# A change to a kernel

A Trainium2 kernel in raw Bass. Each change is traced through the code before it is run; then its result is given, and at the end why.

## The inputs

The reference program's inputs, by name, type and shape:

~~~text
L0_attn_x: float32 [2, 1024, 128]
L0_attn_W_q: float32 [128, 128]
L0_attn_W_k: float32 [128, 128]
L0_attn_W_v: float32 [128, 128]
L0_attn_W_o: float32 [128, 128]
L0_ffn_ln_gamma: float32 [128]
L0_ffn_ln_beta: float32 [128]
L0_ffn_fc1_q: int32 [128, 512]
L0_ffn_fc1_scales: float32 [1, 512]
L0_ffn_fc1_bias: float32 [512]
L0_ffn_fc2_q: int32 [512, 128]
L0_ffn_fc2_scales: float32 [4, 128]
L0_ffn_fc2_bias: float32 [128]
L1_attn_ln_gamma: float32 [128]
L1_attn_ln_beta: float32 [128]
L1_attn_Wq: float32 [128, 128]
L1_attn_bq: float32 [128]
L1_attn_Wk: float32 [128, 128]
L1_attn_bk: float32 [128]
L1_attn_Wv: float32 [128, 128]
L1_attn_bv: float32 [128]
L1_attn_Wo: float32 [128, 128]
L1_attn_bo: float32 [128]
L1_attn_mu: float32 [1, 1, 1, 1]
L1_ffn_w_gate: int32 [384, 128]
L1_ffn_w_up: int32 [384, 128]
L1_ffn_w_down: int32 [128, 384]
L2_attn_norm1_g: float32 [128]
L2_attn_norm1_b: float32 [128]
L2_attn_qkv_w: float32 [384, 128]
L2_attn_proj_w: float32 [128, 128]
L2_attn_proj_b: float32 [128]
L2_attn_norm2_g: float32 [128]
L2_attn_norm2_b: float32 [128]
L2_attn_fc1_w: float32 [512, 128]
L2_attn_fc1_b: float32 [512]
L2_attn_fc2_w: float32 [128, 512]
L2_attn_fc2_b: float32 [128]
L2_ffn_gate_w: float32 [16, 128]
L2_ffn_gate_bias: float32 [16]
L2_ffn_gate_proj: float32 [16, 176, 128]
L2_ffn_up_proj: float32 [16, 176, 128]
L2_ffn_down_proj: float32 [16, 128, 176]
L2_ffn_shared_gate_w: float32 [352, 128]
L2_ffn_shared_up_w: float32 [352, 128]
L2_ffn_shared_down_w: float32 [128, 352]
L3_attn_Wq: float32 [128, 128]
L3_attn_bq: float32 [128]
L3_attn_Wk: float32 [128, 128]
L3_attn_bk: float32 [128]
L3_attn_Wv: float32 [128, 128]
L3_attn_bv: float32 [128]
L3_attn_Wo: float32 [128, 128]
L3_attn_bo: float32 [128]
L3_ffn_Wr: float32 [128, 8]
L3_ffn_br: float32 [8]
L3_ffn_W1: float32 [8, 128, 512]
L3_ffn_b1: float32 [8, 512]
L3_ffn_W2: float32 [8, 512, 128]
L3_ffn_b2: float32 [8, 128]
~~~

## The kernel

This version passes the check below. Parts that the changes do not touch are left out, as marked.

~~~python
import concourse.bass as bass
from concourse import mybir
from contextlib import ExitStack
F32 = mybir.dt.float32
BF16 = mybir.dt.bfloat16
F32R = mybir.dt.float32r
I32 = mybir.dt.int32
ALU = mybir.AluOpType
ACT = mybir.ActivationFunctionType
AX = mybir.AxisListType
P = 128
D = 128
B = 2
S = 1024
TOK = B * S
NT = TOK // P
CH = 512
NC = TOK // CH
TPC = CH // P
H = 16
HD = D // H
HG = 4
NG = B * H // HG
KT = S // P
QH = S // CH
VC = 16
TERMS = 6
ROWS = TERMS * HD
SHIFT = 3
SHIFT0 = 2
Q_PART = (0, 0, 0, 1, 1, 2)
K_PART = (0, 1, 2, 0, 1, 0)
BF16_BIG = 0xF180
BF16_ONE = 0x3F80
SCORE_SCALE = float(HD) ** -0.5
# ... lines 36 to 40 left out
NARENA = 32768
# ... lines 42 to 48 left out
WM = dict(q0=0, qs0=1, k0=2, ks0=3, v0=4, o0=5, q1=6, k1=7, v1=8, o1=9, q2=10, kv2=11, p2=13,
          q3=14, kv3=15, o3=17)
NW = 18
def sandwich(nc, x, w, cols, rows, rope, fc1q, fc2q, s2row, l1int, l2fc, r2w, r2b, moe2, moe2sel,
             r3w, r3b, moe3a, moe3b, consts, out):
    ctx = ExitStack()
    with ctx:
# ... lines 56 to 62 left out
        with nc.sbuf_tensor("SHARED", [P, NARENA + TOK], F32) as shared:
            pass
        ROUNDED = [(a, b, sb(f"ROUNDED{a}", [P, b - a], F32R)) for a, b in zip(PIECES, PIECES[1:])]
        ARENA, hT = shared[:, 0:NARENA], shared[:, NARENA:NARENA + TOK]
        QS_ALL = sb("QS", [P, 2, 2, S], BF16)
        QS = [QS_ALL[:, i] for i in range(2)]
        KS_ALL = sb("KS", [P, 2, 2, S], BF16)
# ... lines 70 to 81 left out
        W = sb("W", [P, NW, D])
# ... lines 83 to 96 left out
        PS = ctx.enter_context(nc.psum_tensor("PS", [P, 8 * CH], F32))
        def bank(i, a=0, b=CH):
            return PS[:, i * CH + a:i * CH + b]
# ... lines 100 to 106 left out
        def chunk(buf, c):
            if isinstance(c, int):
                return buf[:, c * CH:(c + 1) * CH]
            return buf[:, bass.ds(c * CH, CH)]
# ... lines 111 to 120 left out
        COS = arena(6144, S)
        SIN = arena(6144 + S, S)
        PARTS = ARENA[:, 24576:24576 + 6144].bitcast(BF16).rearrange("p (m t n) -> p m t n", m=2, t=3)
        Q0 = [ARENA[:, 8192 + S * i:8192 + S * i + S].bitcast(BF16).rearrange("p (a n) -> p a n", a=2)
              for i in range(3)]
        K0 = [ARENA[:, 8192 + S * i:8192 + S * i + S].bitcast(BF16).rearrange("p (a n) -> p a n", a=2)
              for i in range(3, 6)]
        K0_ALL = ARENA[:, 8192 + 3 * S:8192 + 6 * S].bitcast(BF16)
        TA = arena(14336, CH)
        TB = arena(14336 + CH, CH)
        QF = [arena(30720, CH), arena(30720 + CH, CH)]
        qx = nc.dram_tensor("qx", (B * H, ROWS, S), BF16, kind="Internal").ap()
        kx = nc.dram_tensor("kx", (B * H, ROWS, S), BF16, kind="Internal").ap()
        mx = nc.dram_tensor("mx", (2, SHIFT0 * HG * KT, P), BF16, kind="Internal").ap()
        x_in = [sem(f"x_in{c}") for c in range(NC)]
        w_in = sem("w_in")
        c_in = sem("c_in")
        rope_in = sem("rope_in")
        cbase = sem("cbase")
        v_own = sem("v_own")
# ... lines 141 to 147 left out
        h_ready = sem("h_ready")
# ... lines 149 to 151 left out
        class Own:
            def __init__(self, eng, s):
                self.eng, self.s, self.n = eng, s, 0
# ... lines 155 to 157 left out
            def wait(self):
                self.eng.wait_ge(self.s, self.n)
            def link(self, ins):
                self.mark(ins)
                self.wait()
        class Edge:
# ... lines 164 to 186 left out
            def wait_y(self, eng, c):
                eng.wait_ge(self.y, c + 1 if self.inner else self.n_y(c))
# ... lines 189 to 201 left out
        def dve_y(dve, own, e, c):
            e.wait_y(dve, c)
            if e.add is not None:
                own.wait()
                own.link(dve.scalar_tensor_tensor(out=chunk(XH, c), in0=bank(e.y_at[c]), scalar=e.add,
                                                  in1=chunk(XH, c), op0=ALU.mult, op1=ALU.add))
            dve_stats(dve, own, STY, MVY[:, e.slot], e.y_tile, c).then_inc(y_var, 1)
        def dve_x(dve, own, e, c):
            if e.norm_y:
                dve.wait_ge(y_root, e.n_y(c))
                for t in tiles(c):
                    ins = dve.scalar_tensor_tensor(out=tile(X, t), in0=e.y_tile(t), scalar=RSY[:, e.slot, t:t + 1],
                                                   in1=tile(X, t), op0=ALU.mult, op1=ALU.add)
                ins.then_inc(x_sum, 1)
                dve.wait_ge(x_sum, e.n_y(c))
            elif e.inner:
                e.wait_y(dve, c)
                own.link(dve.tensor_tensor(chunk(XH, c), chunk(XH, c), bank(e.y_at[c]), ALU.add))
# ... lines 220 to 223 left out
        def dve_keep(dve, own, e, c):
            dve.wait_ge(k_root, e.n_keep(c))
            for t in tiles(c):
                ins = dve.tensor_scalar(tile(XH, t), tile(X, t), MVX[:, t, 0:1], RSK[:, t:t + 1],
                                        ALU.subtract, ALU.mult)
            own.mark(ins)
        def dve_shift(dve, own, c):
            own.link(dve.tensor_tensor(SHP[:, :, :], MVY[:, :, four(c), 0].rearrange("p e t -> p t e"),
                                       RSY[:, :, four(c)].rearrange("p e t -> p t e"), ALU.mult))
            own.link(dve.tensor_reduce(out=SHT[:, four(c)], in_=SHP[:, :, :], axis=AX.X, op=ALU.add))
            x3 = chunk(X, c).rearrange("p (t d) -> p t d", d=D)
            dve.tensor_tensor(x3, x3, SHT[:, four(c)].unsqueeze(2).broadcast_to([P, TPC, D]), ALU.subtract)\
               .then_inc(x_done, 1)
        def dve_edge(dve, own, e):
            for s in range(NC + 2):
                if e.norm_y and s < NC:
                    dve_y(dve, own, e, s)
                if 0 <= s - 1 < NC:
                    dve_x(dve, own, e, s - 1)
                if e.keep and 0 <= s - 2 < NC:
                    dve_keep(dve, own, e, s - 2)
        def pool_y(own, e, c):
            pool, k = own.eng, four(c)
            pool.wait_ge(y_var, e.n_y(c))
            own.link(pool.tensor_scalar(VEY[:, k], MVY[:, e.slot, k, 1], 1.0, EPS, ALU.mult, ALU.add))
            pool.tensor_tensor(RSY[:, e.slot, k], VEY[:, k], ROOT[:, k], ALU.pow).then_inc(y_root, 1)
        def pool_x(own, e, c):
            pool, k = own.eng, four(c)
            a, b = (1.0, EPS) if e.eps2 is None else (1.0 + EPS2[e.eps2], EPS * EPS2[e.eps2])
            pool.wait_ge(x_var, e.n_x(c))
            own.mark(pool.tensor_scalar(NMX[:, k], MVX[:, k, 0], -1.0, None, ALU.mult))
            own.link(pool.tensor_scalar(VEX[:, k], MVX[:, k, 1], a, b, ALU.mult, ALU.add))
            own.link(pool.tensor_tensor(RSX[:, k], VEX[:, k], ROOT[:, k], ALU.pow))
            if e.pool_apply:
                for t in tiles(c):
                    ins = pool.tensor_scalar(tile(XN, t), tile(e.stream(), t), NMX[:, t:t + 1], RSX[:, t:t + 1],
                                             ALU.add, ALU.mult)
                ins.then_inc(xn_ready, 1)
            else:
                pool.tensor_tensor(NBX[:, k], NMX[:, k], RSX[:, k], ALU.mult).then_inc(x_scale, 1)
            if e.keep:
                own.link(pool.tensor_scalar(VEK[:, k], MVX[:, k, 1], 1.0, EPS, ALU.mult, ALU.add))
# ... lines 266 to 278 left out
        def act_turned(act, e, c):
            act.wait_ge(xt_ready, e.n_x(c))
            src = bank(e.t_at[c])
            if e.split:
                act.activation(chunk(XH, c), src, ACT.Copy)
                ins = act.activation(chunk(hR, c), src, ACT.Copy)
            elif e.bias is None:
                ins = act.activation(chunk(hT, c), src, ACT.Copy)
            else:
                ins = act.activation(chunk(hT, c), src, ACT.Identity, scale=e.scale, bias=e.bias)
            ins.then_inc(h_ready, 1)
# ... lines 290 to 295 left out
        def pe_turn_x(pe, e, c):
            pe.wait_ge(xn_ready, e.n_x(c))
            for t in tiles(c):
                ins = pe.transpose(bank(e.t_at[c], t % TPC * D, t % TPC * D + D), tile(XN, t), ident[:, :])
            ins.then_inc(xt_ready, 1)
        def pe_edge(pe, e, then=lambda c: None):
            for c in range(NC):
                pe_turn_x(pe, e, c)
                if c:
                    then(c - 1)
            then(NC - 1)
        A = {}
# ... lines 308 to 310 left out
        COMMON = "proj qf rope part0 res part1 part2 vt vall q_wr ld0 ld1 vg o_sb aT aTs "
# ... lines 312 to 320 left out
                return buf[:, g * 256 + a:g * 256 + b]
            return buf[:, bass.ds(g * 256 + a, b - a)]
        def group_place(g, qh):
            v = AT[:, :].rearrange("p (b a i g e) -> p b a g i e", b=B, a=QH, i=TPC, g=HG)
            if isinstance(g, int):
                w = v[:, g // HG, qh, g % HG]
            else:
                w = v[:, bass.ds(g // HG, 1), qh, bass.ds(g % HG, 1)].rearrange("p b g i e -> p (b g i) e")
            return w.rearrange("p i (h d) -> p i h d", h=HG)
        def pe_values(pe, L, n_h, vbias):
            pe.wait_ge(h_ready, n_h)
            if vbias is not None:
                pe.wait_ge(cbase, NBASE)
            for t in range(NT):
                dst = PS[:, 4 * CH + t * D:4 * CH + (t + 1) * D]
                ins = pe.matmul(dst, tile(hT, t), W[:, WM[f"v{L}"], :], start=True, stop=vbias is None)
                if vbias is not None:
                    ins = pe.matmul(dst, ones1[:, :], RWS[:, vbias:vbias + D], start=False, stop=True)
                if t % TPC == TPC - 1:
                    ins.then_inc(A[L, "vt"], 1)
        def act_values(act, L):
            dst = Vall[:, :].rearrange("p (b g k e) -> p b g k e", b=B, g=HG, k=KT)
            for c in range(NC):
                act.wait_ge(A[L, "vt"], c + 1)
                k0 = (c % QH) * TPC
                act.activation(dst[:, c // QH, :, k0:k0 + TPC, :],
                               bank(4 + c).rearrange("p (k g e) -> p g k e", k=TPC, g=HG), ACT.Copy)\
                   .then_inc(A[L, "vall"], 1)
        def pool_group_values(pool, L, g, par):
            pool.tensor_copy(Vg[par][:, :, :, 0:HD],
                             gcols(Vall, g, 0, 256).rearrange("p (k h d) -> p k h d", k=KT, h=HG))\
                .then_inc(A[L, "vg"], 1)
        def pe_project(pe, L, mats):
            for c in range(NC):
                if c == 1:
                    pe.wait_ge(A[L, "vall"], NC)
                if c >= 2:
                    pe.wait_ge(A[L, "qf"], 2 * (c - 1))
                for m, name in enumerate(mats):
# ... lines 360 to 374 stand in the diff
                    dve.wait_ge(A[L, "part2"], i - 1)
                dve.tensor_tensor(QF[m], TA, TB, ALU.add).then_inc(A[L, "qf"], 1)
        def act_split_one(act, L, i):
            c, m = divmod(i, 2)
            dst = PARTS[:, m, :, c * CH:(c + 1) * CH]
            act.wait_ge(A[L, "qf"], i + 1)
# ... lines 381 to 388 stand in the diff
                c, m = divmod(i, 2)
                act.wait_ge(A[L, "proj"], c + 1)
                if i >= 2:
                    act.wait_ge(A[L, "part2"], i - 1)
                act.activation(QF[m], bank(4 * (c % 2) + m), ACT.Identity,
                               bias=col(("bq1", "bk1")[m])).then_inc(A[L, "qf"], 1)
                act_split_one(act, L, i)
        def split(eng, L):
            for i in range(2 * NC):
                c, m = divmod(i, 2)
                dst = PARTS[:, m, :, c * CH:(c + 1) * CH]
                eng.wait_ge(A[L, "part0"], i + 1)
                eng.tensor_tensor(QF[m], QF[m], dst[:, 0], ALU.subtract).then_inc(A[L, "res"], 1)
                eng.wait_ge(A[L, "res"], i + 1)
# ... lines 403 to 415 stand in the diff
                    sp.dma_start(dst[64 * x:64 * x + ROWS, :, :], group_rows(src, g, x))\
                      .then_inc(A[L, f"ld{par}"], 16)
        LD = 64
        def pe_attention_end(pe, L, out_w, bias):
            if L == 0:
                pe.wait_ge(A[0, "a_red"], NG * (NMAX + 1 + QH))
            else:
                pe.wait_ge(A[L, "ot_free"], QH * NG)
            for t in range(NT):
                ins = pe.transpose(PS[:, t * D:(t + 1) * D], tile(AT, t), ident[:, :])
                if t % TPC == TPC - 1:
                    ins.then_inc(A[L, "aT"], 1)
            for t in range(NT):
                if t % TPC == 0:
                    pe.wait_ge(A[L, "aTs"], t // TPC + 1)
                pe_y(pe, t, [(tile(hT, t), W[:, WM[out_w], :])], bias)
        def pe_y(pe, t, pairs, bias, at=4 * CH, ready=None):
            dst = PS[:, at + t * D:at + (t + 1) * D]
            for n, (a, b) in enumerate(pairs):
                ins = pe.matmul(dst, a, b, start=n == 0, stop=bias is None and n == len(pairs) - 1)
            if bias is not None:
                ins = pe.matmul(dst, ones1[:, :], RWS[:, bias:bias + D], start=False, stop=True)
            if t % TPC == TPC - 1:
                ins.then_inc(ready or y_ready, 1)
        def act_attention_end(act, L):
            for c in range(NC):
                act.wait_ge(A[L, "aT"], c + 1)
                act.activation(chunk(hT, c), bank(c), ACT.Copy).then_inc(A[L, "aTs"], 1)
        STEPS = [(0, kt) for kt in range(TPC)] + [(1, kt) for kt in (0, 4, 5, 6, 7, 1, 2, 3)]
        NSTEP = len(STEPS)
        HALF = (TPC, NSTEP)
        MAXES = [(0, 0), (1, 0), (2, 0), (3, 0), (4, 0), (4, 1), (5, 0), (5, 1), (6, 0), (6, 1), (7, 0), (7, 1)]
        NMAX = 2 * len(MAXES)
        LEAD = 10
        RING0 = (4, 5, 7)
        MASKQ = [masks[:, P * i:P * i + P] for i in range(2)]
        MASKK = [masks[:, 2 * P + P * i:2 * P + P * i + P] for i in range(2)]
        EYE64 = masks[:, 4 * P:4 * P + P // 2]
        def max_cols(j):
# ... lines 455 to 541 left out
        def pe_scores(pe, g, s, p):
            qh, kt = STEPS[s]
            q0 = step_cols(s)
            diag = kt // TPC == qh
            for x in range(2):
# ... lines 547 to 551 left out
                ins = pe.matmul(bank(at, q0), K0[g % 3][r, p, kt * P:kt * P + P],
                                Q0[g % 3][r, p, qh * CH + q0:qh * CH + CH], start=True, stop=not diag)
                r = slice(64 * x, 64 * x + 64)
                for half in range(2 if diag else 0):
                    ins = pe.matmul(bank(at, q0 + 64 * half, q0 + 64 * half + 64), MASKK[half][r, :], EYE64[r, :],
                                    start=False, stop=half == 1)
                ins.then_inc(A[0, "b_mm"], 1)
        def act_weights(act, g, s):
            q0 = step_cols(s)
# ... lines 561 to 563 left out
            for h in range(HG):
                n = HG * t + h
                act.wait_ge(A[0, "b_mm"], n + 1)
                act.activation(PB[t % 3][:, h, q0:CH], bank(RING0[n % 3], q0), ACT.Exp, scale=SCORE_SCALE)\
                   .then_inc(A[0, "b_exp"], 1)
        def pe_weighted(pe, t, part):
            g, s = divmod(t, NSTEP)
            qh, kt = STEPS[s]
            q0 = step_cols(s)
            cut = q0 + (CH - q0) // 2 if kt and CH - q0 > 2 * P else CH
            a, b = ((q0, cut), (cut, CH))[part]
            if part == 0:
                pe.wait_ge(A[0, "b_exp"], HG * (t + 1))
                if kt == 0:
                    if g or qh:
                        pe.wait_ge(A[0, "o_sb"], QH * g + qh)
# ... lines 580 to 588 left out
        def act_out0(act, n):
            g, qh = divmod(n, QH)
            act.wait_ge(A[0, "pv"], NSTEP * g + HALF[qh])
            if n:
                act.wait_ge(A[0, "rope"], 2 * NC + n)
            act.activation(OS[:, :], bank(6), ACT.Copy).then_inc(A[0, "o_sb"], 1)
        def pe_out0(pe, slots, n):
            k = slots.take()
            pe_slot_free(pe, k)
            pe.wait_ge(A[0, "o_sb"], n + 1)
            for i in range(TPC):
                ins = pe.transpose(PS[:, slot(k, 0) + i * P:slot(k, 0) + i * P + P], OS[:, i * P:i * P + P],
                                   ident[:, :])
            ins.then_inc(A[0, "a_mm"], 1)
        def dve_out0(dve, slots, n):
            k = slots.take()
            dve.wait_ge(A[0, "a_mm"], k + 1)
            dve.wait_ge(A[0, "a_red"], k)
            v = PS[:, slot(k, 0):slot(k, 0) + CH].rearrange("p (i h e) -> p i h e", i=TPC, h=HG)
            dve.reciprocal(R4[:, :, :], v[:, :, :, HD]).then_inc(A[0, "rope"], 1)
            dve.wait_ge(A[0, "rope"], 2 * NC + n + 1)
            dve.tensor_tensor(group_place(n // QH, n % QH), v[:, :, :, 0:HD],
                              R4[:, :, :].unsqueeze(3).broadcast_to([P, TPC, HG, HD]), ALU.mult)\
               .then_inc(A[0, "a_red"], 1)
        def turn_due(m):
            g, u = divmod(m, NMAX)
            return g - 1 if u == 1 and 1 <= g <= NG else None
        def out_due(g, s):
            if s == 6:
                return QH * g
            return QH * g - 1 if s == 2 and g else None
        def pe_attend0(pe):
            slots = Slots()
            def unit(m):
                pe_max(pe, slots, m)
                if turn_due(m) is not None:
                    pe_max_turn(pe, slots, turn_due(m))
            for m in range(NMAX + LEAD):
                unit(m)
            for g in range(NG):
                for s in range(NSTEP):
                    t = NSTEP * g + s
# ... lines 631 to 636 stand in the diff
                        pe_weighted(pe, t - 1, 0)
                    unit(m + 1)
                    pe_scores(pe, g, s, 1)
                    if t:
                        pe_weighted(pe, t - 1, 1)
                    if out_due(g, s) is not None:
                        pe_out0(pe, slots, out_due(g, s))
            pe_weighted(pe, NSTEP * NG - 1, 0)
            pe_weighted(pe, NSTEP * NG - 1, 1)
            pe_out0(pe, slots, QH * NG - 1)
        def dve_attend0(dve):
            slots = Slots()
            def unit(m):
                dve_max(dve, slots, m)
                if turn_due(m) is not None:
                    dve_max_rows(dve, slots, turn_due(m))
            for m in range(NMAX + LEAD):
                unit(m)
            for g in range(NG):
                for s in range(NSTEP):
                    m = NMAX * (g + 1) + LEAD + 2 * s
                    unit(m)
                    unit(m + 1)
                    if out_due(g, s) is not None:
                        dve_out0(dve, slots, out_due(g, s))
            dve_out0(dve, slots, QH * NG - 1)
        def act_attend0(act):
            for g in range(NG):
                for s in range(NSTEP):
                    act_weights(act, g, s)
                    if s == 0 and g:
                        act_out0(act, QH * g - 1)
                    if s == TPC:
                        act_out0(act, QH * g)
            act_out0(act, QH * NG - 1)
        def sp_load0(sp, g):
            if g >= 3:
                sp.wait_ge(A[0, "b_mm"], HG * NSTEP * (g - 2))
            sp_load_group(sp, 0, Q0[g % 3], K0[g % 3], g, g % 3)
# ... lines 676 to 719 left out
        def pe_weighted1(pe, hf, kt):
            g = hf // QH
# ... lines 722 to 738 left out
        def pe_gated(pe):
# ... lines 740 to 749 left out
            for kt in range(KT):
                if WEIGHT_AT[kt] >= NTILE:
                    pe_weighted1(pe, QH * NG - 1, kt)
            pe_out1(pe, QH * NG - 1)
# ... lines 754 to 771 left out
        def dve_gated(dve):
            for hf in range(QH * NG):
                for j in range(NTILE):
# ... lines 775 to 777 left out
                    dve.tensor_tensor(ex_tile(j), ex_tile(j), GR[w % RING][:, 0:(b - a) * CH], ALU.mult)\
# ... lines 779 to 787 left out
                dve.reciprocal(R4[:, :, :], o[:, :, :, HD]).then_inc(A[1, "rope"], 1)
                dve.wait_ge(A[1, "rope"], hf + 1)
                dve.tensor_tensor(group_place(hf // QH, hf % QH), o[:, :, :, 0:HD],
                                  R4[:, :, :].unsqueeze(3).broadcast_to([P, TPC, HG, HD]), ALU.mult)\
                   .then_inc(A[1, "ot_free"], 1)
        def dve_mu_rows(dve, own):
            t, p0, r1, p1, r2 = MU1[:, 0:1], MUP[:, 0:1], MU1[:, 1:2], MUP[:, 1:2], MU1[:, 2:3]
            own.link(dve.tensor_scalar(t, col("mu"), -1.0 / SCORE_SCALE, None, ALU.mult))
# ... lines 796 to 800 left out
            own.link(dve.tensor_tensor(MUC[:, 0:SHIFT], MUP[:, :], C[:, COLS["sh"]:COLS["sh"] + SHIFT], ALU.mult))
            dve.tensor_reduce(out=MUC[:, SHIFT:SHIFT + 1], in_=MUC[:, 0:SHIFT], axis=AX.X, op=ALU.add)\
               .then_inc(mu_rows, 1)
        def pool_fill1(pool):
# ... lines 805 to 807 left out
            for i in range(2):
                pool.tensor_scalar(QS[i][:, :, :], KS[i], MUC[:, SHIFT:SHIFT + 1], None, ALU.mult)\
                    .then_inc(A[1, "fill"], 1)
                pool.wait_ge(A[1, "fill"], 2 + i)
        def pool_values1(pool):
            for g in range(NG):
                if g >= 2:
                    pool.wait_ge(A[1, "pv"], QH * KT * (g - 1))
# ... lines 816 to 841 left out
        HEADM = arena(3376, H)
# ... lines 843 to 864 left out
        def late(eng, upto):
            for part in range(upto + 1):
                eng.wait_ge(late_in[part], 16 * N_LATE[part])
        def sp_late(sp):
            sp.wait_ge(A[1, "pv"], QH * KT * NG)
            for part, loads in enumerate((
                    ((LI, l1int),),
                    ((arena(2304, 1024), l2fc), (arena(3328, 48), r2w), (arena(3376, H + D), r2b)),
                    ((MG, moe2[0]), (MU, moe2[1]), (MD, moe2[2]), (SEL2, moe2sel.bitcast(BF16))))):
                for dst, src in loads:
                    sp.dma_start(dst, src).then_inc(late_in[part], 16)
            late(sp, 2)
            last = R2 * (NC - 1)
            for part, e0, e1 in ((3, 0, 2), (4, 2, 4), (5, 4, E3)):
                k = slice(e0 * F3, e1 * F3)
                sp.wait_ge(A[5, "gm"], last + min(R2, -(-e1 * F3 // P)))
                if part == 5:
                    sp.wait_ge(A[5, "um"], N5)
                sp.dma_start(M3A[:, k], moe3a[:, k]).then_inc(late_in[part], 16)
                sp.wait_ge(A[5, "um"], last + min(R2, -(-(18880 - 17984 + e1 * F3) // P)))
                if part == 4:
                    sp.wait_ge(A[5, "um"], N5)
                    sp.dma_start(SEL3, r3w.bitcast(BF16)).then_inc(late_in[part], 16)
                sp.dma_start(M3B[:, k], moe3b[:, k]).then_inc(late_in[part], 16)
            for part in (3, 4, 5):
                sp.wait_ge(late_in[part], 16 * N_LATE[part])
        YB = {n: NC * n for n in range(9)}
        def ffn_sems(n):
            for nm in ("f_w", "f_mm", "f_act"):
                A[n, nm] = sem(f"S{n}_{nm}")
        ffn_sems(1)
        ffn_sems(4)
        def pe_ffn(pe, n, n_h, w1, w2, hid, bias):
            pe.wait_ge(h_ready, n_h)
# ... lines 899 to 903 left out
            for c in range(NC):
                for m in range(4):
                    if c:
                        pe.wait_ge(A[n, "f_act"], 4 * (c - 1) + m + 1)
                    pe.matmul(bank(m), w1[:, m * P:m * P + P], chunk(hT, c), start=True, stop=True)\
# ... lines 909 to 920 left out
        def dve_dequant0(dve):
            dve.wait_ge(f0_in, 48)
            dve.tensor_scalar(FW1, FQ1, 128.0, None, ALU.subtract)
            dve.scalar_tensor_tensor(out=FW2, in0=FQ2, scalar=128.0, in1=FS2, op0=ALU.subtract,
                                     op1=ALU.mult).then_inc(A[1, "f_w"], 1)
# ... lines 926 to 930 left out
        def pe_glu(pe, n_h):
            pe.wait_ge(h_ready, n_h)
# ... lines 933 to 938 left out
            for c in range(NC):
                for m in range(M3):
# ... lines 941 to 943 left out
                    pe.matmul(bank(n % 2), LF[:, m * P:m * P + P], chunk(hT, c), start=True, stop=True)
                    pe.matmul(bank(2 + n % 2), LF[:, 384 + m * P:384 + m * P + P], chunk(hT, c),
# ... lines 946 to 955 left out
        def dve_glu(dve):
            for n in range(M3 * NC):
# ... lines 958 to 961 left out
                dve.tensor_tensor(HID3[c % 2][:, m, :], SG3[n % 2], bank(2 + n % 2), ALU.mult)\
# ... lines 963 to 981 left out
        def pe_linear(pe, n, n_h, q, kv, kvrow, z):
            pe.wait_ge(h_ready, n_h)
            for c in range(NC):
                pe.matmul(bank(c), W[:, q, :], chunk(hT, c), start=True, stop=True).then_inc(A[n, "mm"], 1)
            for t in range(NT):
# ... lines 987 to 991 left out
                ins = pe.matmul(dst, tile(hT, t), W[:, kv:kv + 2, :].rearrange("p a b -> p (a b)"),
# ... lines 993 to 1017 left out
        def dve_linear(dve, n, z):
            if z:
                dve.memset(VF[:, :, D:D + 1], 1.0)
            for j in range(NJ):
                dve.wait_ge(A[n, "exp"], j + 1)
                dst = chunk(QFT, j) if j < NC else \
# ... lines 1024 to 1027 left out
            for b in range(B):
                dve.wait_ge(A[n, "kv"], b + 1)
                ins = dve.tensor_tensor(KVB[b][:, 0:D], bank(b, 0, D), BLOCKM, ALU.mult)
                if z:
                    ins = dve.tensor_scalar(KVB[b][:, D:D + H], HEADM, bank(b, D, D + 1), None, ALU.mult)
                ins.then_inc(A[n, "kvb"], 1)
        def pe_linear_norm(pe, n, out_w, bias):
            pe.wait_ge(A[n, "kvb"], B)
            for i in range(NT // 2):
                if i >= 2:
                    pe.wait_ge(A[n, "o"], i - 1)
                for k in range(2):
                    t = 2 * i + k
                    ins = pe.matmul(bank(2 + i % 2, k * 256, k * 256 + D + H), tile(QFT, t),
# ... lines 1042 to 1049 left out
            for t in range(NT):
                if t % TPC == 0:
                    pe.wait_ge(A[n, "aTs"], t // TPC + 1)
                pe_y(pe, t, [(tile(hT, t), W[:, out_w, :])], bias, at=0, ready=A[n, "pj"])
        def act_linear_norm(act, n):
            for c in range(NC):
                act.wait_ge(A[n, "aT"], c + 1)
                act.activation(chunk(hT, c), bank(4 + c), ACT.Copy).then_inc(A[n, "aTs"], 1)
        def dve_linear_norm(dve, own, n):
            for i in range(NT // 2):
# ... lines 1060 to 1064 left out
                own.link(dve.tensor_scalar(r, v[:, :, D:D + H], 1e-6, None, ALU.add))
                own.link(dve.reciprocal(r, r))
                dve.tensor_tensor(XN[:, i * 256:i * 256 + 256].rearrange("p (t h d) -> p t h d", t=2, h=H),
                                  v[:, :, 0:D].rearrange("p t (h d) -> p t h d", h=H),
                                  r.unsqueeze(3).broadcast_to([P, 2, H, HD]), ALU.mult)\
                   .then_inc(A[n, "o"], 1)
        QF6 = XH[:, 0:S]
        KF6 = XH[:, S:2 * S]
        QSF = QS_ALL[:, :, :, :].rearrange("p a b n -> p (a b n)").bitcast(F32)
        VF6 = QSF[:, 0:S].rearrange("p (t e) -> p t e", e=D)
        KVB6 = QSF[:, S:S + D]
# ... lines 1076 to 1078 left out
        def pe_lin_features(pe, c, part):
            if part == 0:
                pe.wait_ge(h_ready, edges[6].n_x(c))
                if c:
                    pe.wait_ge(A[6, "vf"], 2 * c)
                pe.matmul(bank(6), W[:, WM["q3"], :], chunk(hT, c), start=True, stop=True).then_inc(A[6, "mm"], 1)
            else:
                pe.wait_ge(A[6, "exp"], 3 * c + 1)
            kv = W[:, WM["kv3"]:WM["kv3"] + 2, :].rearrange("p a b -> p (a b)")
            for k in range(2):
                t = TPC * c + 2 * part + k
                dst = bank(7 - part, k * 256, k * 256 + 256)
                pe.matmul(dst, tile(hT, t), kv, start=True, stop=False)
                ins = pe.matmul(dst, ones1[:, :], RWS[:, RW["bkv3"]:RW["bkv3"] + 256], start=False, stop=True)
            ins.then_inc(A[6, "mm"], 1)
        def act_lin_features(act, c, part):
            if part == 0:
# ... lines 1096 to 1100 left out
            src = bank(7 - part).rearrange("p (t e) -> p t e", t=2)
            t1, t2 = [x[:, 0:256].rearrange("p (t e) -> p t e", t=2) for x in (TA6 if part else TB6)]
            act.wait_ge(A[6, "mm"], 3 * c + 2 + part)
            if part:
# ... lines 1105 to 1107 left out
            if c == 2 and part == 0:
                act.wait_ge(A[6, "kv"], 1)
            t = TPC * c % KT + 2 * part
            act.activation(VF6[:, t:t + 2, :], src[:, :, D:2 * D], ACT.Copy).then_inc(A[6, "vf"], 1)
        def dve_lin_features(dve, c, part):
            b = c % QH
            if part == 0:
# ... lines 1115 to 1119 left out
            t1, t2 = [x[:, 0:256] for x in (TA6 if part else TB6)]
            at = b * CH + part * 256
            dve.wait_ge(A[6, "exp"], 3 * c + 2 + part)
# ... lines 1123 to 1130 left out
        def dve_lin_kv(dve, b):
            dve.wait_ge(A[6, "kv"], b + 1)
            if b:
                dve.wait_ge(A[6, "aT"], QH * b)
            dve.tensor_tensor(KVB6, bank(7, 0, D), BLOCKM, ALU.mult).then_inc(A[6, "kvb"], 1)
        def pe_lin_out(pe, b):
            pe.wait_ge(A[6, "kvb"], b + 1)
            for c in range(QH * b, QH * b + QH):
                k = c % QH
                pe.matmul(bank(6 + k), KVB6, QF6[:, k * CH:k * CH + CH], start=True, stop=True)\
                  .then_inc(A[6, "aT"], 1)
        def pe_lin_proj(pe, b):
            for c in range(QH * b, QH * b + QH):
                pe.wait_ge(A[6, "aTs"], c + 1)
                for t in tiles(c):
                    pe_y(pe, t, [(tile(hT, t), W[:, WM["o3"], :])], RW["bo3"], at=(6 + c % QH - c) * CH)
        def act_lin_out(act, b):
            for c in range(QH * b, QH * b + QH):
                act.wait_ge(A[6, "aT"], c + 1)
                act.activation(chunk(hT, c), bank(6 + c % QH), ACT.Copy).then_inc(A[6, "aTs"], 1)
        def dve_top_k(dve, own, vals, e, k, sel, best, tmp, nt=NT):
# ... lines 1152 to 1159 left out
            own.link(dve.tensor_scalar(best[:, :, 7:8], best[:, :, 7:8], -1.0, float(k), ALU.mult, ALU.add))
# ... lines 1161 to 1167 left out
            own.link(dve.tensor_tensor(dst, dst, a, ALU.mult))
# ... lines 1169 to 1176 left out
        for n in (5, 7):
            for nm in ("lg", "sc", "sc2", "cw", "cwT", "cwTs") if n == 7 else ("lg", "sc", "cw", "cwT", "cwTs"):
                A[n, nm] = sem(f"S{n}_{nm}")
# ... lines 1180 to 1184 left out
        def pe_logits(pe, n, w, e):
            def chunk_logits(c):
                if c == 0:
                    late(pe, 2)
                pe.wait_ge(h_ready, edges[n].n_x(c))
# ... lines 1190 to 1201 left out
        def act_turn_weights(act, n, rows):
            act.wait_ge(A[n, "cwT"], 1)
            for k in range(2):
                ins = act.activation(CWT[0:rows, k * S:k * S + S], bank(6 + k).bitcast(BF16)[0:rows, :], ACT.Copy)
            ins.then_inc(A[n, "cwTs"], 1)
        def dve_route5(dve, own):
# ... lines 1208 to 1238 left out
            own.link(dve.tensor_tensor(m, v, GR.unsqueeze(2).broadcast_to([P, NT * 4, 4]), ALU.mult))
            dve_top_k(dve, own, TMP, E2, 4, SEL, BEST, (U1, U2, U3))
            own.link(dve.tensor_tensor(SEL, SEL, SC5, ALU.mult))
# ... lines 1242 to 1244 left out
            own.link(dve.tensor_tensor(SEL, SEL, BEST[:, :, 1:2].broadcast_to([P, NT, E2]), ALU.mult))
# ... lines 1246 to 1264 left out
        def pool_rest_of_h(pool, n, c):
            pool.wait_ge(h_ready, edges[n].n_x(c))
            pool.tensor_tensor(chunk(HTL[n], c), chunk(XH, c), chunk(hR, c).bitcast(F32), ALU.subtract)\
# ... lines 1268 to 1278 left out
        def pe_moe5(pe):
# ... lines 1280 to 1290 left out
            for i in range(N5):
                c, r = divmod(i, R2)
                x = (chunk(hR, c), chunk(HTL[5], c))
# ... lines 1294 to 1302 left out
                pe.matmul(bank(4), SEL2[:, k], chunk(CWT, c), start=True, stop=True).then_inc(A[5, "um"], 1)
# ... lines 1304 to 1308 left out
        def pe_beside_moe5(pe, c, r):
            if c and r == (9 if c == 3 else 4):
                if c == 3:
                    pe.wait_ge(A[7, "lgs"], 2)
                elif c == 2:
                    pe.wait_ge(A[6, "vf"], 2)
                pe_turn_y(pe, edges[6], c - 1, OT5, A[5, "ot"], c)
            if c and r == (17 if c == 3 else 9):
                pe_turn_x(pe, edges[6], c - 1)
# ... lines 1318 to 1327 left out
            if c == 3 and r == 4:
                pe_turn_x(pe, edges[7], 0)
            if c == 3 and r == 5:
                pe_turn_x(pe, edges[7], 1)
# ... lines 1332 to 1337 left out
        def act_moe5(act):
# ... lines 1339 to 1343 left out
            def out(c):
                act.wait_ge(A[5, "dm"], R2 * c + R2)
                act.activation(chunk(OT5, c), bank(5), ACT.Copy).then_inc(A[5, "ot"], 1)
# ... lines 1347 to 1378 left out
        def dve_moe5(dve, own):
# ... lines 1380 to 1383 left out
            for i in range(N5):
# ... lines 1385 to 1389 left out
                dve.tensor_tensor(TM5[i % 2], SG5[i % 2], bank(4), ALU.mult).then_inc(A[5, "t"], 1)
# ... lines 1391 to 1395 left out
                dve.tensor_tensor(PR5[i % 2], TM5[i % 2], bank(2 + i % 2), ALU.mult).then_inc(A[5, "p"], 1)
# ... lines 1397 to 1475 left out
        def grid7(i, e):
            at = S + D + i * KT * E3
            return QSF[:, at:at + KT * e].rearrange("p (t e) -> p t e", e=e)
        SC7, SEL7, U7, V7, W7_, BEST7, MX7 = [grid7(i, E3) for i in range(6)] + [grid7(6, 2)]
        def pe_logits7(pe, c):
            pe.wait_ge(h_ready, edges[7].n_x(c))
            for t in tiles(c):
                at = t % TPC * E3
                ins = pe.matmul(bank(6 + c % QH, at, at + E3), tile(XH, t), R3W, start=True, stop=True)
            ins.then_inc(A[7, "lg"], 1)
        def dve_logits7(dve, c):
            dve.wait_ge(A[7, "lg"], c + 1)
            k = slice(c % QH * TPC, c % QH * TPC + TPC)
            dve.tensor_tensor(SC7[:, k], bank(6 + c % QH, 0, TPC * E3).rearrange("p (t e) -> p t e", e=E3),
                              R3B.unsqueeze(1).broadcast_to([P, TPC, E3]), ALU.add).then_inc(A[7, "lgs"], 1)
        def dve_route7_a(dve, own, b):
            dve.wait_ge(A[7, "lgs"], QH * b + QH)
# ... lines 1493 to 1495 left out
        def dve_route7_b(dve, own, b):
# ... lines 1497 to 1499 left out
            own.link(dve.tensor_tensor(SC7, SC7, MX7[:, :, 1:2].broadcast_to([P, KT, E3]), ALU.mult))
# ... lines 1501 to 1503 left out
        def dve_route7_c(dve, own, b):
            dve.wait_ge(A[7, "sc2"], 2 * b + 2)
            own.link(dve.tensor_tensor(SEL7, SEL7, SC7, ALU.mult))
            own.link(dve.tensor_reduce(out=MX7[:, :, 0:1], in_=SEL7, axis=AX.X, op=ALU.add))
            own.link(dve.reciprocal(MX7[:, :, 1:2], MX7[:, :, 0:1]))
            own.link(dve.tensor_tensor(SEL7, SEL7, MX7[:, :, 1:2].broadcast_to([P, KT, E3]), ALU.mult))
# ... lines 1510 to 1520 left out
        def act_turn_weights7(act, b):
            act.wait_ge(A[7, "cwT"], b + 1)
            act.activation(CWT[0:3 * E3, b * S:b * S + S], bank(6).bitcast(BF16)[0:3 * E3, :], ACT.Copy)\
# ... lines 1524 to 1527 left out
        def pe_moe7(pe):
# ... lines 1529 to 1542 left out
            def spread(n):
# ... lines 1544 to 1548 left out
                if n % (QH * E3) == 0:
                    pe.wait_ge(A[7, "cwTs"], c // QH + 1)
                pe.matmul(bank(5), SEL3[:, e * P:e * P + P], chunk(CWT, c), start=True, stop=True)\
                  .then_inc(A[7, "wr"], 1)
            for i in range(N7 + 8):
                c, m = divmod(i, M7)
                if i < N7:
# ... lines 1556 to 1562 left out
                    pe_parts(pe, bank(i % 3), (M3AH[:, at], M3AL[:, at]), (chunk(hR, c), chunk(HTL[7], c)),
# ... lines 1564 to 1570 left out
        def pe_beside_moe7(pe, c, m):
# ... lines 1572 to 1575 left out
            if c == 0 and m == 10:
                pe.wait_ge(A[6, "vf"], 5)
                pe_turn_x(pe, edges[6], 3)
# ... lines 1579 to 1588 left out
            if c == 1 and m == 9:
                pe_turn_x(pe, edges[7], 2)
            if c == 1 and m == 10:
                pe_turn_x(pe, edges[7], 3)
# ... lines 1593 to 1650 left out
        def dve_moe7(dve, own):
            dve_y(dve, own, edges[6], 3)
            dve_x(dve, own, edges[6], 3)
            def station(n, k):
# ... lines 1655 to 1660 left out
                elif k == 1:
# ... lines 1662 to 1666 left out
                elif k == 2:
# ... lines 1668 to 1671 left out
                    dst = chunk(ACC7, c) if e == 0 else CC7
                    dve.tensor_tensor(dst, CB7, bank(5), ALU.mult).then_inc(A[7, "cc"], 1)
                elif e:
                    dve.wait_ge(A[7, "cc"], n + 1)
                    dve.tensor_tensor(chunk(ACC7, c), chunk(ACC7, c), CC7, ALU.add).then_inc(A[7, "acc"], 1)
# ... lines 1677 to 1734 left out
        edges = {0: Edge(0),
                 1: Edge(1, 0, y_ready, eps2=1, keep=True, scale=col("g0"), bias=col("b0")),
                 2: Edge(2, 1, y_ready, add=0.5, eps2=2, scale=col("g1"), bias=col("bb1")),
                 3: Edge(3, 2, y_ready),
                 4: Edge(4, 3, y_ready, eps2=1, keep=True, scale=col("g2a"), bias=col("b2a")),
                 "4b": Edge("4b", None, A[4, "pj"], y_at=(0, 1, 2, 3), inner=True, scale=col("g2b"), bias=col("b2b")),
# ... lines 1741 to 1744 left out
        def turned(n):
            return edges[n].n_x(NC - 1)
# ... lines 1747 to 1749 left out
        def _(sp):
# ... lines 1751 to 1755 left out
            sp.dma_start(W[:, :, :], w).then_inc(w_in, 16)
            sp.dma_start(C[:, :], cols).then_inc(c_in, 16)
            sp.dma_start(RWS[:, :], rows).then_inc(c_in, 16)
            sp.dma_start(masks[:, :], consts.bitcast(BF16)).then_inc(c_in, 16)
            sp.dma_start(COS, rope[0]).then_inc(rope_in, 16)
            sp.dma_start(SIN, rope[1]).then_inc(rope_in, 16)
# ... lines 1762 to 1771 left out
            sp.wait_ge(out_done, 16 * NC)
        @block.gpsimd
        def _(pool):
            pool.memset(ident[:, :], 0.0).then_inc(p_own, 1)
            pool.memset(identb[:, :], 0.0).then_inc(p_own, 1)
            pool.memset(ones1[:, :], 1.0).then_inc(cbase, 1)
            pw = Own(pool, pw_own)
            pw.mark(pool.memset(ROOT[:, :], -0.5))
            pool.wait_ge(p_own, 2)
            for m in (ident, identb):
                pool.affine_select(out=m[:, :], in_=m[:, :], compare_op=ALU.not_equal, fill=1.0,
                                   base=0, pattern=[[-1, P]], channel_multiplier=1).then_inc(cbase, 1)
            for par in range(2):
                pool.memset(Vg[par][:, :, :, HD:VC], 0.0).then_inc(p_own, 1)
                pool.wait_ge(p_own, 3 + par)
                ins = pool.memset(Vg[par][:, :, :, HD:HD + 1], 1.0)
            ins.then_inc(p_own, 1)
            pool.wait_ge(p_own, 5)
            pool_edge(pw, edges[0])
            split(pool, 0)
            pool.wait_ge(A[0, "vall"], NC)
            pool_attend0(pool)
            pool.wait_ge(A[0, "vg"], NG)
            pool_fill1(pool)
            pool_edge(pw, edges[1])
            pool_edge(pw, edges[2])
            pool.wait_ge(A[1, "vall"], NC)
            pool_values1(pool)
            pool_edge(pw, edges[3])
            late(pool, 2)
            pool_split_weights(pool, 5, 0, MG, MGH, MGL)
            pool_edge(pw, edges[4])
            pool_split_weights(pool, 5, 1, MU, MUH, MUL)
            pool_edge(pw, edges["4b"])
            pool_edge(pw, edges[5])
            pool.wait_ge(y_ready, YB[5])
            pool_split_weights(pool, 5, 2, MD, MDH, MDL)
            for c in range(NC):
                pool_rest_of_h(pool, 5, c)
            pool_from_moe5(pool, pw)
# ... lines 1812 to 1824 stand in the diff
            pe.wait_ge(A[1, "f_w"], 1)
            pe_ffn(pe, 1, turned(1), FW1, FW2, HID0, RW["fc2b"])
            pe_edge(pe, edges[2])
            pe_values(pe, 1, turned(2), RW["bv1"])
            pe_project(pe, 1, ("q1", "k1"))
            pe.wait_ge(A[1, "qf"], 2 * NC)
            pe.wait_ge(A[1, "ld0"], LD)
            pe_gated(pe)
            pe_attention_end(pe, 1, "o1", RW["bo1"])
            pe_edge(pe, edges[3])
            pe_glu(pe, turned(3))
            pe_edge(pe, edges[4])
            late(pe, 1)
            pe_linear(pe, 4, turned(4), WM["q2"], WM["kv2"], None, 1)
            pe_linear_norm(pe, 4, WM["p2"], RW["pb2"])
            pe_edge(pe, edges["4b"])
            pe_ffn(pe, 4, turned("4b"), L2A, L2B, HID4, RW["fc2b2"])
            pe_edge(pe, edges[5], pe_logits(pe, 5, R2W, E2))
            pe.wait_ge(A[5, "sc"], 1)
            pe_turn_weights(pe, 5, CWB5, 51)
            pe_moe5(pe)
            pe_moe7(pe)
        @block.scalar
# ... lines 1848 to 1855 stand in the diff
            act_ffn(act, 1, HID0, ACT.Silu, lambda m: col("s1", m), lambda m: col("fb1", m))
            act_edge(act, edges[2])
            act_values(act, 1)
            act_bias_split(act, 1)
            act_gated(act)
            act_attention_end(act, 1)
            act_edge(act, edges[3])
            act_glu(act)
            act_edge(act, edges[4])
            act_linear(act, 4, None)
            act_linear_norm(act, 4)
            act_edge(act, edges["4b"])
            act_ffn(act, 4, HID4, ACT.Gelu, None, lambda m: col("fb2", m))
            act_edge(act, edges[5])
            act.wait_ge(A[5, "lg"], 1)
            act.activation(SC5.rearrange("p t e -> p (t e)"), bank(6, 0, NT * E2), ACT.Sigmoid)\
               .then_inc(A[5, "sc"], 1)
            act_turn_weights(act, 5, 51)
            act_moe5(act)
            act_moe7(act)
# ... lines 1876 to 1888 stand in the diff
            dve_edge(dve, own, edges[2])
            split(dve, 1)
            dve_gated(dve)
            dve_edge(dve, own, edges[3])
            dve.wait_ge(late_in[0], 16 * N_LATE[0])
            dve.tensor_scalar(LF, LI, 1.0 / 127.0, None, ALU.mult).then_inc(A[3, "w"], 1)
            dve_glu(dve)
            dve_edge(dve, own, edges[4])
            late(dve, 1)
            dve_linear(dve, 4, 1)
            dve_linear_norm(dve, own, 4)
            dve_edge(dve, own, edges["4b"])
            dve_edge(dve, own, edges[5])
            late(dve, 2)
            dve_route5(dve, own)
            dve_moe5(dve, own)
            dve_moe7(dve, own)
_OUTS = [((B, S, D), "float32")]
def layout(inputs):
    import numpy as np
    f = {k: np.ascontiguousarray(v) for k, v in inputs.items()}
    swap = np.arange(D) ^ 1
    T = lambda a: a.T
    w = [T(f["L0_attn_W_q"]), T(f["L0_attn_W_q"][swap]), T(f["L0_attn_W_k"]), T(f["L0_attn_W_k"][swap]),
         T(f["L0_attn_W_v"]), T(f["L0_attn_W_o"]),
         T(f["L1_attn_Wq"]), T(f["L1_attn_Wk"]), T(f["L1_attn_Wv"]), T(f["L1_attn_Wo"]),
         T(f["L2_attn_qkv_w"][0:128]), T(f["L2_attn_qkv_w"][128:256]), T(f["L2_attn_qkv_w"][256:384]),
         T(f["L2_attn_proj_w"]),
         T(f["L3_attn_Wq"]), T(f["L3_attn_Wk"]), T(f["L3_attn_Wv"]), T(f["L3_attn_Wo"])]
    w = np.stack(w, 1)
    by = lambda a, n: a.reshape(n, P).T
    cols = [f["L0_ffn_ln_gamma"][:, None], f["L0_ffn_ln_beta"][:, None], by(f["L0_ffn_fc1_scales"][0], 4),
            by(f["L0_ffn_fc1_bias"], 4), f["L1_attn_ln_gamma"][:, None], f["L1_attn_ln_beta"][:, None],
            f["L1_attn_bq"][:, None], f["L1_attn_bk"][:, None],
            np.broadcast_to(f["L1_attn_mu"].reshape(1, 1), (P, 1)),
            f["L2_attn_norm1_g"][:, None], f["L2_attn_norm1_b"][:, None],
            f["L2_attn_norm2_g"][:, None], f["L2_attn_norm2_b"][:, None], by(f["L2_attn_fc1_b"], 4),
            f["L3_attn_bq"][:, None], f["L3_attn_bk"][:, None],
            by(f["L3_ffn_b1"].reshape(-1), 32), f["L3_ffn_b2"].T,
            (np.arange(P)[:, None] % 64 == ROWS + np.arange(SHIFT)[None]).astype(np.float32)]
# ... lines 1929 to 1933 left out
    inv = np.float32(10000.0) ** (np.float32(-2.0) * np.arange(HD // 2, dtype=np.float32) / np.float32(HD))
    ang = np.arange(S, dtype=np.float32)[:, None] * inv[None, :]
    d = np.arange(D) % HD
    cos = np.cos(ang).astype(np.float32).T[d // 2]
    sin = np.sin(ang).astype(np.float32).T[d // 2] * np.where(d % 2 == 0, -1.0, 1.0)[:, None].astype(np.float32)
    rope = np.stack([cos, sin]).astype(np.float32)
# ... lines 1940 to 1951 left out
    head = np.arange(D) // HD
    headm = (head[:, None] == np.arange(H)[None]).astype(np.float32)
# ... lines 1954 to 1957 left out
    moe2 = np.stack([T(rows_of(f["L2_ffn_gate_proj"], f["L2_ffn_shared_gate_w"])),
# ... lines 1959 to 1972 left out
def kernel(**inputs):
# ... lines 1974 to 1987 left out
    for i, (shape, dtype) in enumerate(_OUTS):
# ... lines 1989 to 1993 left out
~~~

## The check

Each version is built for the chip and then run in the instruction-level simulator with its race detector on. The run must end, and the outputs must be finite and agree with the reference within bounds. A version can fail by a data race, a semaphore race, a deadlock, NaN or inf, wrong values, a read of memory that it has not written, or a refusal by the build. The simulator fills memory that was never written with NaN and refuses most reads of bytes that still belong to an earlier tile. The race detector takes semaphore waits and drains, with what follows from them, as order. Queue order serves between TensorE's matmuls and transposes, except in the row-tile case below; on another engine it does not order a compute instruction's write after an earlier compute instruction's read, whatever the distance. It also counts as data races, when nothing orders them, two engines on one PSUM bank and 32-partition quadrant, reads included; two matmuls from different row tiles of one tiling mode into one bank and quadrant; and two Pool instructions in which different Q7 cores both read or both write the same 16 partitions, the cores being counted from each operand's start partition. A wait on an engine's compute instruction covers its earlier compute instructions. Most reads of SBUF or PSUM bytes last written under another tensor's name are refused, padding included.

## Change 1, to the kernel above

~~~diff
--- before.py
+++ after.py
@@ -360,15 +360,37 @@
                     ins = pe.matmul(bank(4 * (c % 2) + m), W[:, WM[name], :], chunk(hT, c),
                                     start=True, stop=True)
                 ins.then_inc(A[L, "proj"], 1)
-        def dve_rope(dve, L):
-            for i in range(2 * NC):
+        def qkv0_bank(c, m):
+            return bank((4, 0)[c % 2] + m)
+        def pe_qkv0(pe):
+            pe_turn_x(pe, edges[0], 0)
+            pe_turn_x(pe, edges[0], 1)
+            pe.wait_ge(w_in, 16)
+            for c in range(NC):
+                if c == 0:
+                    pe.wait_ge(h_ready, 1)
+                elif c == 1:
+                    pe_turn_x(pe, edges[0], 2)
+                    pe_turn_x(pe, edges[0], 3)
+                    pe.wait_ge(h_ready, NC)
+                else:
+                    pe.wait_ge(A[0, "qf"], 2 * (c - 1))
+                for m, name in enumerate(("q0", "qs0", "k0", "ks0")):
+                    ins = pe.matmul(qkv0_bank(c, m), W[:, WM[name], :], chunk(hT, c), start=True, stop=True)
+                    if m % 2:
+                        ins.then_inc(A[0, "proj"], 1)
+            pe.wait_ge(A[0, "qf"], 2 * (NC - 1))
+            pe_values(pe, 0, turned(0), None)
+            pe.wait_ge(A[0, "qf"], 2 * NC)
+        def dve_rope(dve, L, i0, i1):
+            for i in range(i0, i1):
                 c, m = divmod(i, 2)
                 pos = slice((c % QH) * CH, (c % QH) * CH + CH)
-                dve.wait_ge(A[L, "proj"], c + 1)
+                dve.wait_ge(A[L, "proj"], i + 1)
                 if i:
                     dve.wait_ge(A[L, "qf"], i)
-                dve.tensor_tensor(TA, bank(4 * (c % 2) + 2 * m), COS[:, pos], ALU.mult)
-                dve.tensor_tensor(TB, bank(4 * (c % 2) + 2 * m + 1), SIN[:, pos], ALU.mult)\
+                dve.tensor_tensor(TA, qkv0_bank(c, 2 * m), COS[:, pos], ALU.mult)
+                dve.tensor_tensor(TB, qkv0_bank(c, 2 * m + 1), SIN[:, pos], ALU.mult)\
                    .then_inc(A[L, "rope"], 1)
                 dve.wait_ge(A[L, "rope"], i + 1)
                 if i >= 2:
@@ -381,8 +403,8 @@
             act.activation(dst[:, 0], QF[m], ACT.Copy).then_inc(A[L, "part0"], 1)
             act.wait_ge(A[L, "res"], i + 1)
             act.activation(dst[:, 1], QF[m], ACT.Copy).then_inc(A[L, "part1"], 1)
-        def act_split(act, L):
-            for i in range(2 * NC):
+        def act_split(act, L, b):
+            for i in range(2 * QH * b, 2 * QH * b + 2 * QH):
                 act_split_one(act, L, i)
         def act_bias_split(act, L):
             for i in range(2 * NC):
@@ -403,13 +425,21 @@
                 eng.wait_ge(A[L, "part1"], i + 1)
                 eng.tensor_tensor(dst[:, 2], QF[m], dst[:, 1], ALU.subtract)\
                    .then_inc(A[L, "part2"], 1)
+        def stack(eng, L, b, m):
+            dst, parts = ((qx, Q_PART), (kx, K_PART))[m]
+            eng.wait_ge(A[L, "part2"], 2 * QH * (b + 1))
+            for t, part in enumerate(parts):
+                eng.dma_start(dst[b * H:(b + 1) * H, t * HD:(t + 1) * HD, :],
+                              PARTS[:, m, part, b * S:(b + 1) * S]).then_inc(A[L, "q_wr"], 16)
+        def stacked(sp, L, b):
+            sp.wait_ge(A[L, "q_wr"], 16 * 2 * TERMS * (b + 1))
+        def act_stack0(act):
+            stack(act, 0, 0, 1)
         def sp_stack(sp, L, b):
-            sp.wait_ge(A[L, "part2"], 2 * QH * (b + 1))
-            for m, (dst, parts) in enumerate(((qx, Q_PART), (kx, K_PART))):
-                for t, part in enumerate(parts):
-                    sp.dma_start(dst[b * H:(b + 1) * H, t * HD:(t + 1) * HD, :],
-                                 PARTS[:, m, part, b * S:(b + 1) * S]).then_inc(A[L, "q_wr"], 16)
-            sp.wait_ge(A[L, "q_wr"], 16 * 2 * TERMS * (b + 1))
+            stack(sp, L, b, 0)
+            if (L, b) != (0, 0):
+                stack(sp, L, b, 1)
+            stacked(sp, L, b)
         def sp_load_group(sp, L, q, k, g, par):
             for x in range(2):
                 for dst, src in ((q, qx), (k, kx)):
@@ -631,6 +661,7 @@
                     m = NMAX * (g + 1) + LEAD + 2 * s
                     unit(m)
                     if s == 0:
+                        pe.wait_ge(A[0, "vall"], NC)
                         pe.wait_ge(A[0, f"m_ld{g % 3}"], 32 * (g // 3 + 1))
                     pe_scores(pe, g, s, 0)
                     if t:
@@ -1812,13 +1843,7 @@
         @block.tensor
         def _(pe):
             pe.wait_ge(cbase, NBASE)
-            pe_edge(pe, edges[0])
-            pe.wait_ge(w_in, 16)
-            pe.wait_ge(c_in, 48)
-            pe.wait_ge(v_own, 1)
-            pe_values(pe, 0, turned(0), None)
-            pe_project(pe, 0, ("q0", "qs0", "k0", "ks0"))
-            pe.wait_ge(A[0, "qf"], 2 * NC)
+            pe_qkv0(pe)
             pe_attend0(pe)
             pe_attention_end(pe, 0, "o0", None)
             pe_edge(pe, edges[1])
@@ -1848,8 +1873,10 @@
         def _(act):
             act_edge(act, edges[0])
             act.wait_ge(c_in, 48)
+            act_split(act, 0, 0)
+            act_stack0(act)
+            act_split(act, 0, 1)
             act_values(act, 0)
-            act_split(act, 0)
             act_attend0(act)
             act_attention_end(act, 0)
             act_edge(act, edges[1])
@@ -1876,13 +1903,13 @@
         @block.vector
         def _(dve):
             own = Own(dve, v_own)
+            dve_edge(dve, own, edges[0])
+            dve.wait_ge(rope_in, 32)
+            dve_rope(dve, 0, 0, 2 * QH)
             dve.memset(K0_ALL, 1.0).then_inc(A[0, "ones"], 1)
-            own.link(dve.memset(bank(6), 0.0))
-            dve_edge(dve, own, edges[0])
+            dve_rope(dve, 0, 2 * QH, 2 * NC)
             dve.wait_ge(c_in, 48)
             dve_mu_rows(dve, own)
-            dve.wait_ge(rope_in, 32)
-            dve_rope(dve, 0)
             dve_attend0(dve)
             dve_dequant0(dve)
             dve_edge(dve, own, edges[1])
~~~

### Trace

1. The hunks in order.
- `dve_rope` gains a range. It waits `proj >= i + 1` and takes banks from `qkv0_bank`. New `pe_qkv0` interleaves transposes and Q/K projections, then issues the values, with `proj` incremented twice per chunk.
- `act_split` gains a batch argument.
- `stack`/`stacked`/`act_stack0` are new: batch 0's `kx` DMAs move to the ACT queue, still on `q_wr`.
- `pe_attend0` gains a `vall` wait at `s == 0`.
- The PE block calls `pe_qkv0`, so its `c_in` and `v_own` waits go.
- In the ACT block `act_values` moves behind both splits.
- In the DVE block the bank 6 memset goes, the `K0_ALL` memset moves between the rope halves, and `dve_mu_rows` moves behind rope.

2. Banks of the projections. `bank((4, 0)[c % 2] + m)` gives c=0: 4..7, c=1: 0..3, c=2: 4..7, c=3: 0..3. Do they meet the transposes in `bank(e.t_at[c])`? The table for edge 0 is in left-out lines. The printed code has edge 5 writing logits into bank 6 between transposes, and values going to 4..7, which fits transposes in 0..3. On that reading c=0 writes 4..7 while ACT may read 1. Chunk 1 writes 0..3 only after `h_ready >= NC` (4), that is, after ACT has copied all four transposes. No shared bank is left unordered.

3. Reuse of banks.
- c=2 waits `qf >= 2`. DVE increments `qf` once per i, after `rope >= i + 1`, so both reads for i=0 and i=1 in banks 4..7 are done.
- c=3 waits `qf >= 4`, so i=2,3 in banks 0..3 are done.
- `pe_values` writes 4..7 after `qf >= 2 * (NC - 1)` = 6, so i=4,5 are done. DVE may meanwhile read 0..3 for i=6,7, which are other banks.
- `qf >= 8` precedes `pe_attend0`.
Every reuse has its wait.

4. Count of `proj`. `if m % 2` increments after m=1 and m=3, giving 2 per chunk and 8 in all. For i=0 the wait is 1: banks 4 and 5 are written. For i=3 it is 4: banks 2 and 3 of c=1. For i=7 it is 8. An increment on the second matmul covers the first, because matmuls complete in program order, as the Trainium skill's TensorE page states. Layer 1 still uses `pe_project` with one increment per chunk and `act_bias_split` with `c + 1`, so it is unaffected.

5. Could the engines wait on each other? PE c=0 needs `h_ready` 1 and `w_in` 16. Then PE issues transposes 2 and 3, which need only `xn_ready`. DVE i=2 needs `part2 >= 1`, which Pool raises after ACT's `part0` and `part1` of i=0. ACT enters `act_split(0, 0)` after the edge and `c_in`. PE c=2 needs `qf` 2 and c=3 needs `qf` 4, and neither needs values. ACT then waits `part2 >= 4` in `act_stack0`; its own `part1` number 4 is already issued and Pool needs nothing else for i=3. The second split needs `qf` 8, thus `proj` 8, which PE issues before values. `act_values` comes last; Pool waits `vall` after its split. The order is acyclic among the printed lines.

6. The moved DMAs. ACT issues six copies from `PARTS[:, 1, part, 0:S]`. Are their bytes complete? `part2 >= 4` follows Pool's write of part 2, and Pool waited `part1 >= 4`, which covers ACT's parts 0 and 1. So even the ACT-written parts are finished before the DMA is issued. Count: SP 6 × 16 = 96 plus ACT 96 = 192 = `16 * 2 * TERMS * 1`. Can batch 1 increments fill that wait early? They are issued by `sp_stack` for b=1, on the same SP queue, which first passes `stacked` of batch 0 if the batches are taken in order. The batch 1 total is 384. The wait needs every increment then possible, so no partial set meets it. ACT can issue DMAs by hardware descriptors.

7. Removed `c_in` wait on PE. PE later reads `RWS` and `masks`. Is that still ordered? ACT waits `c_in >= 48` before its first `part0`; Pool's `part2` follows `part0`; DVE's i=2 waits `part2 >= 1` before `qf` 3; PE waits `qf >= 8` before attention. The order follows through semaphores. The `ident` constant keeps `cbase`.

8. Removed memset of bank 6. `act_out0` copies all 128 partitions of `bank(6)`, while the weighted matmuls probably fill `VC` = 16 rows of each 32. Are the other rows ever written? Projection m=2 for c=0 and c=2 writes bank 6 over 128 partitions, and `pe_values` tiles t=8..11 write all 512 columns, under the same tensor `PS`. The padding rows hold finite V values. The division reads only columns `0:HD` and `HD`. The `has_written` state also comes from those `start=True` matmuls, as before. The `v_own` wait guarded only this memset in the printed code. `Own` counts from zero relatively, so the shorter count stays consistent.

9. The `vall` wait. The old one was in the projection. Now PE runs max units m=0..33 before it. Their slots are in left-out lines, but `RING0 = (4, 5, 7)` and bank 6 leave banks 0..3 for the slots. `pe_scores` into 4, 5, 7 and `pe_weighted` into 6 come after `vall >= 4`, hence after ACT's reads of banks 4..7. Closed on that reading.

10. `K0_ALL` covers arena columns 11264 to 14336; TA starts at 14336, COS/SIN end at 8192, PARTS starts at 24576. The memset touches no rope operand. Its increment of `ones` stays; the consumer is left out. The memset needs only rope i=0..3, which does not depend on K0 loads, so a later `ones` makes no cycle there. `dve_mu_rows` still follows `c_in`, and its shown consumer family is layer 1's fill.

11. `Vall` is now written later. Pool reads it after `vall`, and its readers have not moved ahead. `hT` is read later by `pe_values`, but its next writer waits for `aT`, incremented by later PE work.

12. Forecast. No printed line yields a fault. The riskiest access is ACT's whole-bank read of bank 6 without the memset, closed by `pe_values` writing all of it; next is the early max phase, closed by `qf >= 2 * NC` for banks 0..3 and the new `vall` wait for the rest. The residual doubt lies in the left-out slot, `t_at` and SP lines.

Verdict before the run: it passes the check (chance of passing: 84 in 100).

### Result

The version passed the check. It also gave the right result on a Trainium2 chip.

## Why change 1 passed

A near version failed with a data race:

~~~text
PsumBankConflict: PSUM bank conflict (core 0): PE WRITE(PS) and the earlier Activation READ(PS) both use PSUM bank 4, partitions 0-31, and nothing orders them: the earlier instruction is Activation instruction #43 and engine PE is only synchronized with Activation instructions through #42.
Prior Instruction I-9889 : ACT Activation wait:S[L0_vt]>=1 out=[dt.float32@XH_set:[[2048, 128], [256, 4], [1, 128]]] in=[dt.float32@PS_set+2048:[[4096, 128], [32, 4], [128, 4], [1, 32]], 0, 1, 0] func=ActivationFunctionType.Copy  update:S[L0_vall]++1
[cut]
~~~

From that version to this one:

~~~diff
--- before.py
+++ after.py
@@ -662,4 +662,5 @@
                     unit(m)
                     if s == 0:
+                        pe.wait_ge(A[0, "vall"], NC)
                         pe.wait_ge(A[0, f"m_ld{g % 3}"], 32 * (g // 3 + 1))
                     pe_scores(pe, g, s, 0)
~~~

The easiest place to break was the handover of banks 4 to 7 from `act_values` to the attention ring. The change moves `act_values(act, 0)` behind both `act_split` calls and drops the layer 0 use of `pe_project`, whose `if c == 1:` branch waits `vall`. With that wait gone from layer 0, the last wait in `pe_qkv0` is `qf >= 2 * NC`; it orders PE after DVE's rope reads, not after ACT's later copies of the value banks.

`RING0 = (4, 5, 7)` makes the first `pe_scores` write bank 4. The line `pe.wait_ge(A[0, "vall"], NC)` at `s == 0` stands before it, and before `pe_weighted`, so all four ACT copies are done.

The near version differs by that line alone. Its message names a PE write and an ACT read of `PS` bank 4, the read waiting `L0_vt>=1` and incrementing `L0_vall`: the c = 0 copy of `act_values`. PE was synchronized with ACT only through the instruction before it. The PE instruction is not printed; likely it is the first score matmul. The rule, two engines on one bank and quadrant need an order, comes from the check, the message and the Trainium skill's PSUM page.

The trace in hindsight. Step 9 decided it: it pairs `RING0 = (4, 5, 7)` and bank 6 with `vall >= 4`, the very line the near version lacks. Step 10's addresses stand: `6144 + S + S` is 8192, and `PARTS` starts at 24576. Step 6's sum also holds: 96 + 96 = 192. One count in step 9 is false: at g = 0, s = 0 the loop's own `unit(m)`, with m = 24 + 10 = 34, also stands before the `vall` wait, so the units ahead of it are m = 0..34 and not 0..33. Its conclusion is unchanged. Steps 2 and 9 rested on left-out lines for `t_at` and the max slots, step 8 on the left-out weighted matmuls, and step 6 on the SP order of batches. The pass settles these doubts for the simulator: no conflict in the early max phase, no unordered transposes, no read of unwritten bank 6. The right result on the chip is reported separately.

To carry over. When an evacuation of PSUM banks is moved later on its engine and the block that waited for it is replaced, check that the next writer of those banks still has a wait from which that evacuation's completion follows, not only a wait on an earlier stage.
